# A change to a kernel

A Trainium2 kernel in raw Bass. Each change is traced through the code before it is run; then its result is given, and at the end why.

## The inputs

From the reference program:

~~~python
kernel_name = 'mk_sandwich_d2_jaxref_r8_62d920'
~~~

The reference program's inputs, by name, type and shape:

~~~text
L0_attn_x: float32 [2, 1024, 512]
L0_attn_w1: float32 [512, 512]
L0_attn_w2: float32 [512, 512]
L0_attn_b2: float32 [512]
L0_attn_sparse_mask: float32 [512, 512]
L0_ffn_gate_q: int32 [1376, 512]
L0_ffn_gate_scale: float32 [1376]
L0_ffn_gate_A: float32 [512, 32]
L0_ffn_gate_B: float32 [32, 1376]
L0_ffn_up_q: int32 [1376, 512]
L0_ffn_up_scale: float32 [1376]
L0_ffn_up_A: float32 [512, 32]
L0_ffn_up_B: float32 [32, 1376]
L0_ffn_down_q: int32 [512, 1376]
L0_ffn_down_scale: float32 [512]
L0_ffn_down_A: float32 [1376, 32]
L0_ffn_down_B: float32 [32, 512]
L1_attn_wq: float32 [512, 512]
L1_attn_wk: float32 [128, 512]
L1_attn_wv: float32 [128, 512]
L1_attn_wo: float32 [512, 512]
L1_ffn_A: float32 [8, 16, 512]
L1_ffn_B: float32 [8, 512, 16]
L1_ffn_Wr: float32 [8, 512]
L1_ffn_br: float32 [8]
~~~

## The kernel

This version passes the check below. Parts that the changes do not touch are left out, as marked.

~~~python
from contextlib import ExitStack
import numpy as np
import concourse.bass as bass
from concourse import mybir
F32 = mybir.dt.float32
BF16 = mybir.dt.bfloat16
F16 = mybir.dt.float16
I32 = mybir.dt.int32
ALU = mybir.AluOpType
ACT = mybir.ActivationFunctionType
AXX = mybir.AxisListType.X
ds = bass.ds
P = 128
BATCH, SEQ, D = 2, 1024, 512
TILES = BATCH * SEQ // P
SEQ_TILES = SEQ // P
DC = D // P
INNER = 1376
IT = (INNER + P - 1) // P
I_LAST = INNER - (IT - 1) * P
RANK = 32
Q_ZERO, Q_STEP, LR_SCALE = 7.5, 0.005, 0.02
HEADS, KV, HD = 32, 8, 16
GQ = HEADS // KV
CHUNK = 16
# ... lines 26 to 43 stand in the diff
SLOT = IT * D
UPQ_AT, DOWNQ_AT, GATEQ_AT = REG, REG + SLOT, REG + 2 * SLOT
WD_AT, HT_AT, WQKV_AT = DOWNQ_AT, UPQ_AT, GATEQ_AT
WU_AT = GATEQ_AT + 3 * DC * D
WG_AT = WU_AT + DC * INNER // 2
ATTN0_AT = WG_AT + DC * INNER // 2
GATE_LOW_AT = ATTN0_AT + DC * D
UP_LOW_AT = GATE_LOW_AT + INNER // 2
# ... lines 52 to 59 left out
ARENA = 53100
class Count:
    def __init__(self, sem):
        self.sem, self.total, self.base, self.n = sem, 0, 0, 0
    def enter(self, i, per):
        self.base, self.n, self.per = i * per + self.total, 0, per
    def leave(self, turns):
        assert self.n == self.per, (self.n, self.per)
        self.total += turns * self.per
        self.base, self.n = self.total, 0
    def settle(self):
        self.total, self.base, self.n = self.base + self.n, self.base + self.n, 0
    def mark(self, ins):
        ins.then_inc(self.sem, 1)
        self.n += 1
    def wait(self, eng):
        eng.wait_ge(self.sem, self.base + self.n)
    def wait_apart(self, eng, turnstile):
        self.wait(eng)
        eng.sem_inc(turnstile, 1)
class Mem:
    def __init__(self, nc, ctx):
        self.nc, self.ctx = nc, ctx
        self.arena = ctx.enter_context(nc.sbuf_tensor("arena", [P, ARENA], F32))
        self.banks = [ctx.enter_context(nc.psum_tensor(f"bank{i}", [P, 512], F32)) for i in range(8)]
        self.turnstile, self.last_in = self.sem("turnstile"), self.sem("last_in")
        c = CONST_AT
        self.ident = self.f32(c, P); c += P
        self.causal = self.bf16(c, P); c += P // 2
# ... lines 89 to 94 stand in the diff
        self.sin = self.f32(c, SEQ_TILES * HD); c += SEQ_TILES * HD
        self.eps = self.f32(c, TILES); c += TILES
        self.half = self.f32(c, TILES); c += TILES
# ... lines 98 to 106 left out
        self.rs = [self.f32(c + i, 1) for i in range(2)]; c += 2
        self.ms = [self.f32(c + i, 1) for i in range(2)]; c += 2
# ... lines 109 to 115 stand in the diff
        return self.arena[:, at:at + (n + 1) // 2].bitcast(BF16)[:, 0:n]
    def f16(self, at, n):
        return self.arena[:, at:at + (n + 1) // 2].bitcast(F16)[:, 0:n]
# ... lines 119 to 124 left out
        def take(n, dtype=F32):
            words = n if dtype == F32 else (n + 1) // 2
            view = {F32: self.f32, BF16: self.bf16, F16: self.f16}[dtype](place[0], n)
            place[0] += words
            assert place[0] <= limit, place[0]
            return view
# ... lines 131 to 133 left out
def rstd_all(pool, m, seq, a=0, b=TILES):
    mv = m.mv_next.rearrange("p (t s) -> p t s", s=2)[:, a:b]
    rstd, shift, scaled_mean = m.rstd[:, a:b], m.shift[:, a:b], m.ve16[:, a:b]
    seq.mark(pool.tensor_tensor(out=rstd, in0=mv[:, :, 1], in1=m.eps[:, a:b], op=ALU.add))
    seq.wait(pool)
    seq.mark(pool.tensor_tensor(out=shift, in0=rstd, in1=m.half[:, a:b], op=ALU.pow))
    seq.wait(pool)
    seq.mark(pool.tensor_copy(rstd, shift))
    seq.wait(pool)
    seq.mark(pool.tensor_tensor(out=scaled_mean, in0=mv[:, :, 0], in1=rstd, op=ALU.mult))
    seq.wait(pool)
    return pool.tensor_tensor(out=shift, in0=m.zero16[:, a:b], in1=scaled_mean, op=ALU.subtract)
def branch_stats(dve, m, seq, p, y):
    seq.mark(dve.bn_stats(out=m.stats[p], in_=y))
    seq.wait_apart(dve, m.turnstile)
    return dve.bn_aggr(out=m.mv[p], in_=m.stats[p])
def branch_rstd(pool, m, seq, p):
    seq.mark(pool.tensor_tensor(out=m.ve[p], in0=m.mv[p][:, 1:2], in1=m.eps[:, 0:1], op=ALU.add))
    seq.wait(pool)
    return pool.tensor_tensor(out=m.rs[p], in0=m.ve[p], in1=m.half[:, 0:1], op=ALU.pow)
def branch_add(dve, m, seq, p, y, tile, last=False):
    x = m.x(tile)
    seq.mark(dve.scalar_tensor_tensor(out=m.ms[p], in0=m.mv[p][:, 0:1], scalar=-1.0, in1=m.rs[p],
                                      op0=ALU.mult, op1=ALU.mult))
    seq.mark(dve.scalar_tensor_tensor(out=x, in0=y, scalar=m.rs[p], in1=x, op0=ALU.mult, op1=ALU.add))
    seq.wait(dve)
    if last:
        return dve.tensor_scalar(out=x, in0=x, scalar1=m.ms[p], scalar2=None, op0=ALU.add)
    seq.mark(dve.tensor_scalar(out=x, in0=x, scalar1=m.ms[p], scalar2=None, op0=ALU.add))
    seq.wait_apart(dve, m.turnstile)
    seq.mark(dve.bn_stats(out=m.stats_x[p], in_=x))
    seq.wait_apart(dve, m.turnstile)
    seq.mark(dve.bn_aggr(out=m.mv_x[p], in_=m.stats_x[p]))
    seq.wait(dve)
# ... lines 168 to 174 left out
def load_gated_weights(sp, m, dram, GB, UB, down_scale):
# ... lines 176 to 182 left out
    sp.dma_start(down_scale, dram["down_scale"].unsqueeze(0).to_broadcast([P, D])).then_inc(m.low_in, 16)
def setup_and_sparse(nc, m, s, dram):
# ... lines 185 to 187 left out
    take = m.taker(WORK, DAT_AT)
    xn, xT, y = [take(D) for _ in range(2)], [take(D) for _ in range(2)], [take(D) for _ in range(Y)]
    cst, st16 = take(6 * P), take(6 * TILES)
# ... lines 191 to 209 left out
    dve_seq, pool_seq = Count(s("a_dve_seq")), Count(s("a_pool_seq"))
    with nc.Block() as block:
        @block.sync
        def _(sp):
            for c in range(DC):
                sp.dma_start(W1[:, c * D:(c + 1) * D], dram["w1"][c * P:(c + 1) * P, :]).then_inc(w_in[c], 16)
                sp.dma_start(W2T[:, c * D:(c + 1) * D], dram["w2T"][c * P:(c + 1) * P, :]).then_inc(w_in[c], 16)
                if c == 0:
                    sp.dma_start(cst, dram["consts"][:, 0:6 * P]).then_inc(consts_in, 16)
# ... lines 219 to 222 left out
            for row in (0, 32, 64):
                sp.dma_start(b2[row:row + 1, :], dram["b2"].rearrange("(a d) -> a d", a=1)).then_inc(b2_in, 16)
# ... lines 225 to 233 left out
        def _(pool):
# ... lines 235 to 238 left out
            pool.memset(ones, 1.0).then_inc(consts_ready, 1)
            pool.wait_ge(consts_in, 16)
# ... lines 241 to 246 stand in the diff
            pool.tensor_copy(m.own_chunk, cst[:, 2 * P:3 * P])
            pool.tensor_copy(m.cos, cst[:, 3 * P:4 * P])
            pool.tensor_copy(m.sin, cst[:, 4 * P:5 * P])
            pool.tensor_copy(m.chunk_before, cst[:, 5 * P:5 * P + CPT])
            pool.tensor_copy(m.chunk_own, cst[:, 5 * P + CPT:5 * P + 2 * CPT])
            for first, end in ((0, 4), (4, TILES)):
                pool.wait_ge(x_stats, end)
                rstd_all(pool, m, pool_seq, first, end).then_inc(rstd_ready, 1)
            two = slice(RANK, 2 * RANK)
            def alone(ins):
                pool_seq.mark(ins)
                pool_seq.wait(pool)
# ... lines 259 to 266 left out
            for u in range(TILES // 2):
                for p in range(2):
                    pool.wait_ge(stats_ready, u * 2 + p + 1)
                    branch_rstd(pool, m, pool_seq, p).then_inc(branch_rstd_ready, 1)
# ... lines 271 to 351 left out
        def _(dve):
# ... lines 353 to 368 left out
            two, three = slice(32, 64), slice(64, 65)
# ... lines 370 to 402 left out
def gated(nc, m, s, dram):
    G = 4
    W = [m.f16(at, DC * INNER) for at in (WG_AT, WU_AT)]
    low = [low_factor(m, at) for at in (GATE_LOW_AT, UP_LOW_AT)]
    both_A = m.f32(BOTH_A_AT, DC * 2 * RANK)
    take = m.taker(WORK, DAT_AT)
    xT, high, rest = take(DC * G * P), take(DC * G * P, F16), take(DC * G * P, F16)
# ... lines 410 to 421 left out
    dve_seq, pool_seq = Count(s("b_dve_seq")), Count(s("b_pool_seq"))
# ... lines 423 to 426 left out
    def rows(i):
# ... lines 428 to 434 left out
    with nc.Block() as block:
# ... lines 436 to 559 left out
        def _(dve):
# ... lines 561 to 579 left out
            def part_h(g, i):
                r = rows(i)
                high, rest = halves_of(HT_AT, i)
                dve.wait_ge(h_high_ready, g * IT + (i + 2))
                dve.tensor_tensor(out=rest[0:r, :], in0=h[i % 2][0:r, :], in1=high[0:r, :], op=ALU.subtract).then_inc(h_rest_ready, 1)
            def group(g, last_group):
                for i in range(IT):
                    r = rows(i)
                    for k, out in enumerate((gate[i % 2], up)):
# ... lines 589 to 593 left out
                        dve.scalar_tensor_tensor(out=out[0:r, :], in0=m.banks[k][0:r, :], scalar=m.scales[0:r, k * IT + i:k * IT + i + 1],
                                                 in1=low_sum[k][0:r, :], op0=ALU.mult, op1=ALU.add).then_inc(combined, 1)
# ... lines 596 to 598 left out
                    dve.tensor_tensor(out=h[i % 2][0:r, :], in0=up[0:r, :],
                                      in1=silu[i % 2][0:r, :], op=ALU.mult).then_inc(h_ready, 1)
# ... lines 601 to 625 left out
            def part_down(i):
                r = rows(i)
                high, rest = halves_of(WD_AT, i)
                dve.wait_ge(wd_high_ready, i + 1)
                dve.tensor_tensor(out=rest[0:r, :], in0=wd[i % 2][0:r, :], in1=high[0:r, :], op=ALU.subtract).then_inc(wd_ready, 1)
# ... lines 631 to 640 left out
        def _(pool):
            rstd_all(pool, m, pool_seq).then_inc(rstd_ready, 1)
            pool_seq.settle()
            def group(g, _):
                pool_seq.enter(g, G)
                for t in range(G):
                    pool.wait_ge(stats_ready, g * G + (t + 1))
                    branch_rstd(pool, m, pool_seq, t % 2).then_inc(branch_rstd_ready, 1)
            over_groups(pool, group)
def project(nc, m, s, dram):
    W = m.f32(WQKV_AT, DC * QKV)
    take = m.taker(WORK, ARENA - SEQ)
# ... lines 653 to 660 stand in the diff
    products, raw_ready, v_ready, spun_ready = s("c_products"), s("c_raw"), s("c_v"), s("c_spun")
    rotated_ready, high_ready, high_rows_ready = s("c_rotated"), s("c_high"), s("c_high_rows")
    rows_ready, rows_out = s("c_rows_ready"), [s(f"c_rows_out{b}") for b in range(2)]
    v_blank, rows_in = s("c_v_blank"), s("c_rows_in")
    dve_seq, pool_seq = Count(s("c_dve_seq")), Count(s("c_pool_seq"))
# ... lines 666 to 672 stand in the diff
        return heads(ap[:, HEADS * HD:QK]).unsqueeze(2).to_broadcast([P, KV, n, HD])
# ... lines 674 to 680 stand in the diff
                    to = dram["rows"][b * KV:(b + 1) * KV].rearrange("k p (t w) -> p k t w", t=SEQ_TILES)[:, :, ds(i, 1), :].squeeze(2)
                    sp.wait_ge(high_rows_ready, k + 1)
                    sp.wait_ge(rows_ready, k + 1)
                    sp.dma_start(to[:, :, 0:GQ * ROWS], q_rows[b].rearrange("p (k w) -> p k w", k=KV)).then_inc(rows_out[b], 16)
                    sp.dma_start(to[:, :, GQ * ROWS:], k_rows[b].rearrange("p (k w) -> p k w", k=KV)).then_inc(rows_out[b], 16)
# ... lines 686 to 715 left out
        def _(act):
# ... lines 717 to 719 left out
            def keep(k, b):
                act.wait_ge(turned, k + 1)
                act.activation(xT[b], m.banks[b][:, :], ACT.Copy).then_inc(xT_ready, 1)
            def evacuate(i, b):
# ... lines 724 to 727 left out
                act.activation(raw[b][:, D:QK], m.banks[4 + b][:, 0:QK - D], ACT.Copy).then_inc(raw_ready, 1)
                v = v_all.rearrange("p (b k t c) -> p b k t c", b=BATCH, k=KV, t=SEQ_TILES)[:, b]
                act.activation(v[:, :, ds(i, 1), 0:HD].squeeze(2), heads(m.banks[4 + b][:, QK - D:QKV - D]), ACT.Copy).then_inc(v_ready, 1)
            def cut(i, b):
                k = i * 2 + b
                act.wait_ge(rotated_ready, k + 3)
# ... lines 734 to 740 stand in the diff
            for b in range(2):
                normed(0, b)
# ... lines 743 to 758 left out
        def _(pool):
            v = v_all.rearrange("p (n c) -> p n c", c=32)
            pool.memset(v[:, :, HD + 1:], 0.0)
            pool.memset(v[:, :, HD:HD + 1], 1.0).then_inc(v_blank, 1)
            rstd_all(pool, m, pool_seq).then_inc(rstd_ready, 1)
            pool.sem_inc(rotated_ready, 2)
            for b in range(2):
                pool.sem_inc(rows_out[b], 32)
            pool_seq.settle()
            with pool.Fori(0, SEQ_TILES) as i:
                for b in range(2):
# ... lines 770 to 772 left out
                    pool.sem_inc(m.turnstile, 1)
                    h = HD // 2
                    for lo, hi in ((0, h), (h, 0)):
                        last = pool.tensor_tensor(out=heads(spun[b])[:, :, lo:lo + h], in0=heads(raw[b])[:, :, hi:hi + h],
                                                  in1=sin[:, :, lo:lo + h].to_broadcast([P, QK // HD, h]), op=ALU.mult)
                    last.then_inc(spun_ready, 1)
        @block.vector
# ... lines 780 to 788 stand in the diff
                    dve.wait_ge(raw_ready, k + 1)
                    dve_seq.mark(dve.tensor_tensor(out=heads(rotated[b]), in0=heads(raw[b]),
                                                   in1=cos.to_broadcast([P, QK // HD, HD]), op=ALU.mult))
                    dve_seq.wait(dve)
                    dve.wait_ge(spun_ready, k + 1)
# ... lines 794 to 815 stand in the diff
    spare = m.taker(LWORK, WO_PARTS_AT)
    N = GQ * P
# ... lines 818 to 844 stand in the diff
    mask_ready, minus_ready = s("d_mask"), s("d_minus")
    mask_turned, mask_kept = s("d_mask_turned"), s("d_mask_kept")
    masked_scored, probs_ready, summed = s("d_masked_scored"), s("d_probs"), s("d_summed")
# ... lines 848 to 859 stand in the diff
    class Step:
        def __init__(self, t, k):
            self.g, self.at, self.k, self.p = t * 2 + k // SEQ_TILES, k % SEQ_TILES, k, k // SEQ_TILES % 2
            self.i = ORDER[self.at]
# ... lines 864 to 870 stand in the diff
        return [st for st in steps if st.exists], Step(t, 2 * u).g, u % 4
    def is_first(g):
        return isinstance(g, int) and g == 0
    def ring_of_score(st, number):
        closes = 0 if is_first(st.g) else min((st.at + 1) // 2, CLOSES) - CLOSES
        return st.g * RING + (score_at[st.at] + number + closes)
    def ring_of_close(g, place):
        last = isinstance(g, int) and g == GROUPS
        return g * RING + ((0 if last else score_at[2 * place + 1]) + place - CLOSES)
    def bank_of_score(st, number):
        closes = 0 if is_first(st.g) else min((st.at + 1) // 2, CLOSES)
        return (score_at[st.at] + number + closes) % 3
    def closed_bank(g, place):
        return ((0 if isinstance(g, int) and g == GROUPS else score_at[2 * place + 1]) + place) % 3
    def stages(t, u):
# ... lines 886 to 892 stand in the diff
            at = min((first + BURST + 1.7) / (len(tiles) + 1.5), 0.985)
# ... lines 894 to 908 stand in the diff
        places = [(starts[max(n - ahead, 0)] / at if front else 0.99, x) for n, x in enumerate(scores)]
# ... lines 910 to 915 left out
    def over_units(eng, body, seq=None, per=0):
        for u in range(4):
            body(0, u)
        if seq:
            seq.settle()
        with eng.Fori(0, GROUPS // 2 - 1) as t:
            if seq:
                seq.enter(t, per)
            for u in range(4, SEQ_TILES + 4):
                body(t, u)
        if seq:
            seq.leave(GROUPS // 2 - 1)
        for u in range(4, SEQ_TILES + 4):
            body(GROUPS // 2 - 1, u)
    with nc.Block() as block:
        @block.sync
        def _(sp):
            def load_rows(g, p):
                sp.dma_start(staged[p], dram["rows"][ds(g, 1)].squeeze(0)).then_inc(staged_in[p], 16)
            def load_v(g, p):
                sp.dma_start(v_staged[p], m.arena[:, ds(g * (SEQ_TILES * 32) + V_AT, SEQ_TILES * 32)]).then_inc(v_in[p], 16)
            def store(g, p):
                sp.wait_ge(reduced, ring_of_close(g + 1, CLOSES - 1) + 4)
                sp.dma_start(m.arena[:, ds(g * (SEQ_TILES * GQ * HD) + O_AT, SEQ_TILES * GQ * HD)], o_staged[p]).then_inc(stored[p], 16)
# ... lines 940 to 952 left out
            for p in range(2):
                sp.wait_ge(stored[p], 16 * (GROUPS // 2 + 1))
        @block.tensor
        def _(pe):
            def turn_q(st):
# ... lines 958 to 964 stand in the diff
                    pe.wait_ge(top_kept, g * TT + half)
                if half == 0:
# ... lines 967 to 998 stand in the diff
                bank = back_bank[u % 2]
# ... lines 1000 to 1008 stand in the diff
                elif extra:
# ... lines 1010 to 1012 left out
            def weigh(tiles):
                done, at = tiles[-1][0], tiles[-1][1]
                pe.wait_ge(probs_ready, done.g * BK + (back_at[done.at] + at + 3))
# ... lines 1016 to 1025 left out
            def close(t, u):
# ... lines 1027 to 1029 left out
                pe.wait_ge(reduced, ring + 1)
                bank = score_bank[closed_bank(g, place)]
                for n, st in enumerate(steps):
                    last = pe.transpose(bank[:, n * P:(n + 1) * P], ot[st.slot], m.ident)
                last.then_inc(scored, 1)
            def body(t, u):
                for stage, st, n in schedule(t, u):
# ... lines 1037 to 1045 left out
                        masked_score(st, n)
                    elif stage == "burst":
# ... lines 1048 to 1053 stand in the diff
                turn_q(Step(0, k))
            over_units(pe, body)
        @block.scalar
        def _(act):
            act.sem_inc(probs_ready, 2)
# ... lines 1059 to 1074 stand in the diff
                act.wait_ge(summed, st.g * BK + (u + 1))
                act.activation(probs[u % PROBS], back_bank[u % 2][:, :], ACT.Exp, scale=float(HD) ** -0.5).then_inc(probs_ready, 1)
            def keep_sums(st):
                act.wait_ge(summed, st.g * BK + (back_at[st.at + 1] + PROBS))
                act.activation(ot[st.slot], sums[st.k % 2], ACT.Copy).then_inc(ot_ready, 1)
            def body(t, u):
# ... lines 1081 to 1093 left out
            for k in range(2):
                keep_q(Step(0, k))
# ... lines 1096 to 1101 stand in the diff
                steps, g, place = closing(t, u)
                n, inv = len(steps), inverse[place]
                dve.wait_ge(scored, ring_of_close(g, place) + 1)
# ... lines 1105 to 1108 left out
                dve_seq.wait(dve)
# ... lines 1110 to 1114 left out
                last.then_inc(reduced, 1)
            def choose(front):
                p, p4 = front.k % 2, front.k % 4
                i = front.i
                n = (i + 1) * CPT
# ... lines 1120 to 1175 stand in the diff
                for st in front[:1]:
                    choose(st)
                if closing(t, u)[0]:
# ... lines 1179 to 1214 stand in the diff
                    for h in range(GQ):
                        last = pool.tensor_scalar(out=chunk_diag[st.slot][:, h * P:(h + 1) * P], in0=m.ident_bf,
                                                  scalar1=own_dropped[p4][:, h:h + 1], scalar2=NEG, op0=ALU.mult, op1=ALU.mult)
                    last.then_inc(diag_ready, 1)
# ... lines 1219 to 1233 stand in the diff
    sp.dma_start(m.f32(LBT_AT, D), dram["lora_BT"]).then_inc(m.last_in, 16)
    sp.dma_start(m.f32(BR_AT, LORA_H)[0:1, :], dram["br"].rearrange("(a h) -> a h", a=1)).then_inc(m.last_in, 16)
LAST_LOADS = 4
# ... lines 1237 to 1243 left out
WO_UNIT = 64.0
def output_weights(m):
    n = DC * D
    return m.f32(WOT_AT, n), m.f16(WO_PARTS_AT, n), m.f16(WO_PARTS_AT + n // 2, n)
def output_and_routed(nc, m, s, dram):
    (_, wo_high, wo_rest), low_w = output_weights(m), m.f32(LOWW_AT, DC * LOW_N)
    LR = LORA_H * LORA_R
    take = m.taker(LWORK, WO_PARTS_AT)
    two = lambda n: [take(n) for _ in range(2)]
# ... lines 1253 to 1256 left out
    ls, lsT, e, score = two(P), two(P), two(LORA_H), two(LORA_H)
    peak, total, share = two(1), two(1), two(1)
# ... lines 1259 to 1269 left out
    dve_seq, pool_seq = Count(s("e_dve_seq")), Count(s("e_pool_seq"))
# ... lines 1271 to 1276 left out
    with nc.Block() as block:
        @block.sync
        def _(sp):
            def gather(k):
# ... lines 1281 to 1283 left out
                sp.dma_start(o_tile[k % 2].rearrange("p (k c) -> p k c", k=KV), o_all[:, b, :, t, :]).then_inc(gathered[k % 2], 16)
# ... lines 1285 to 1296 left out
        def _(pe):
# ... lines 1298 to 1322 left out
            def low(k):
# ... lines 1324 to 1326 left out
                bank = low_bank[k % 2]
# ... lines 1328 to 1395 left out
        def _(dve):
# ... lines 1397 to 1410 left out
            def shares(k):
# ... lines 1412 to 1417 left out
                dve.tensor_tensor(out=ls[p].rearrange("p (h r) -> p h r", h=LORA_H), in0=low_bank[p][:, 0:LR].rearrange("p (h r) -> p h r", h=LORA_H),
                                  in1=score[p].unsqueeze(2).to_broadcast([P, LORA_H, LORA_R]), op=ALU.mult).then_inc(ls_ready, 1)
            keep_o_rest(0)
            for k in rounds():
                if holds(k - LAG_LS):
                    n = k - LAG_LS
                    dve.wait_ge(low_made, n + 1)
                    dve.tensor_reduce(out=peak[n % 2], in_=low_bank[n % 2][:, LR:LOW_N], axis=AXX, op=ALU.max, negate=True).then_inc(peak_ready, 1)
# ... lines 1426 to 1438 left out
        def _(pool):
            def root(c, k):
# ... lines 1441 to 1443 left out
                pool_seq.wait(pool)
                pool_seq.mark(pool.tensor_tensor(out=rstd[c][p], in0=var[c][p], in1=m.half[:, 0:1], op=ALU.pow))
                pool_seq.wait(pool)
                pool_seq.mark(pool.tensor_tensor(out=mean[c][p], in0=mv[c][p][:, 0:1], in1=rstd[c][p], op=ALU.mult))
                pool_seq.wait(pool)
                pool.tensor_tensor(out=shift[c][p], in0=m.zero16[:, 0:1], in1=mean[c][p], op=ALU.subtract).then_inc(rstd_ready[c], 1)
# ... lines 1450 to 1454 left out
            pool_seq.wait(pool)
# ... lines 1456 to 1469 left out
def shape_constants():
    c = np.zeros((P, 6 * P), np.float32)
    row, col = np.arange(P)[:, None], np.arange(P)[None, :]
# ... lines 1473 to 1479 left out
    sin[:, :HD // 2] *= -1
    lay = lambda t: t.reshape(SEQ_TILES, P, HD).transpose(1, 0, 2).reshape(P, SEQ_TILES * HD)
# ... lines 1482 to 1494 stand in the diff
          "br": "L1_ffn_br"}
def rows_by_chunk(a):
# ... lines 1497 to 1510 left out
def kernel(**inputs):
# ... lines 1512 to 1514 left out
    consts, key_rows = shape_constants()
    arrays = {"consts": consts, "key_rows": key_rows}
    arrays |= {short: np.ascontiguousarray(inputs[name]) for short, name in _NAMES.items()}
    arrays["x"] = arrays["x"].reshape(BATCH * SEQ, D)
    turned = turned_weights({name: np.asarray(a) for name, a in inputs.items() if name.startswith("L")})
# ... lines 1520 to 1526 stand in the diff
    return r.results[0]["out"].reshape(BATCH, SEQ, D)
~~~

## The check

Each version is built for the chip and then run in the instruction-level simulator with its race detector on. The run must end, and the outputs must be finite and agree with the reference within bounds. A version can fail by a data race, a semaphore race, a deadlock, NaN or inf, wrong values, a read of memory that it has not written, or a refusal by the build. The simulator fills memory that was never written with NaN and refuses most reads of bytes that still belong to an earlier tile.

## Change 1, to the kernel above

~~~diff
--- before.py
+++ after.py
@@ -26,18 +26,21 @@
 CPT = P // CHUNK
 TOPK = 8
 PARTS = 3
-ROWS = 6 * HD
+TERMS = 3
+ROWS = TERMS * HD
+MASK_AT = 64
 LORA_H, LORA_R = 8, 16
 EPS = 1e-5
 NEG = -float(2.0 ** 100)
+DROP = -60000.0
 TAKEN = 3e38
 QK = (HEADS + KV) * HD
 QKV = QK + KV * HD
 GROUPS = BATCH * KV
 ST_TILE = (GQ + 1) * ROWS
 ST_W = SEQ_TILES * ST_TILE
-MASK_ROWS = 3 * CPT + PARTS
-KROWS = ROWS + MASK_ROWS
+MASK_ROWS = (SEQ_TILES - 2) * CPT + 1
+KROWS = MASK_AT + MASK_ROWS
 X_AT = 0
 CONST_AT = X_AT + TILES * D
 REG = CONST_AT + 1152
@@ -89,6 +92,7 @@
         self.own_chunk = self.bf16(c, P); c += P // 2
         self.ident_bf = self.bf16(c, P); c += P // 2
         self.ident4 = self.bf16(c, 4 * P); c += 2 * P
+        self.ident_half = self.f16(c, P); c += P // 2
         self.chunk_before = self.f32(c, CPT); c += CPT
         self.chunk_own = self.f32(c, CPT); c += CPT
         self.cos = self.f32(c, SEQ_TILES * HD); c += SEQ_TILES * HD
@@ -109,7 +113,7 @@
         self.stats_x = [self.f32(c + 6 * i, 6) for i in range(2)]; c += 12
         self.mv_x = [self.f32(c + 2 * i, 2) for i in range(2)]; c += 4
         assert c <= REG, c - CONST_AT
-        self.key_aug = [self.bf16(ARENA - (2 - i) * SEQ // 2, SEQ) for i in range(2)]
+        self.key_aug = [self.f16(ARENA - (2 - i) * SEQ // 2, SEQ) for i in range(2)]
     def f32(self, at, n):
         return self.arena[:, at:at + n]
     def bf16(self, at, n):
@@ -241,6 +245,7 @@
             pool.wait_ge(consts_ready, 1)
             pool.tensor_copy(m.ident, cst[:, 0:P]).then_inc(consts_ready, 1)
             pool.tensor_copy(m.ident_bf, cst[:, 0:P])
+            pool.tensor_copy(m.ident_half, cst[:, 0:P])
             for h in range(4):
                 pool.tensor_copy(m.ident4[:, h * P:(h + 1) * P], cst[:, 0:P])
             pool.tensor_copy(m.causal, cst[:, P:2 * P])
@@ -653,8 +658,8 @@
     xn, xT = [take(D) for _ in range(2)], [take(D) for _ in range(2)]
     raw, spun = [take(QK) for _ in range(2)], [take(QK) for _ in range(2)]
     rotated = [take(QK) for _ in range(2)]
-    part = [[take(QK, BF16) for _ in range(PARTS)] for _ in range(2)]
-    q_rows, k_rows = [take(HEADS * ROWS, BF16) for _ in range(2)], [take(KV * ROWS, BF16) for _ in range(2)]
+    part = [[take(QK, F16) for _ in range(2)] for _ in range(2)]
+    q_rows, k_rows = [take(HEADS * ROWS, F16) for _ in range(2)], [take(KV * ROWS, F16) for _ in range(2)]
     key_rows = take(SEQ)
     v_all = m.f32(V_AT, GROUPS * SEQ_TILES * 32)
     rstd_ready, xn_ready, turned, xT_ready = s("c_rstd"), s("c_xn"), s("c_turned"), s("c_xT")
@@ -666,7 +671,7 @@
     def heads(ap):
         return ap.rearrange("p (h d) -> p h d", d=HD)
     def slots(ap):
-        return ap.rearrange("p (h r d) -> p h r d", r=6, d=HD)
+        return ap.rearrange("p (h r d) -> p h r d", r=TERMS, d=HD)
     def q_of(ap, n):
         return heads(ap[:, 0:HEADS * HD]).unsqueeze(2).to_broadcast([P, HEADS, n, HD])
     def k_of(ap, n):
@@ -674,7 +679,7 @@
     with nc.Block() as block:
         @block.sync
         def _(sp):
-            sp.dma_start(key_rows[ROWS:KROWS, :], dram["key_rows"]).then_inc(rows_in, 16)
+            sp.dma_start(key_rows[MASK_AT:KROWS, :], dram["key_rows"]).then_inc(rows_in, 16)
             with sp.Fori(0, SEQ_TILES) as i:
                 for b in range(2):
                     k = i * 2 + b
@@ -734,7 +739,7 @@
                 act.activation(part[b][0], rotated[b], ACT.Copy).then_inc(high_ready, 1)
                 act.wait_ge(rows_out[b], i * 32 + 32)
                 act.wait_ge(high_ready, k + 1)
-                act.activation(slots(q_rows[b])[:, :, 0:3, :], q_of(part[b][0], 3), ACT.Copy).then_inc(high_rows_ready, 1)
+                act.activation(slots(q_rows[b])[:, :, 0:2, :], q_of(part[b][0], 2), ACT.Copy).then_inc(high_rows_ready, 1)
             act.sem_inc(v_ready, 2)
             act.wait_ge(rstd_ready, 1)
             act.wait_ge(v_blank, 1)
@@ -780,9 +785,10 @@
         def _(dve):
             dve.wait_ge(rows_in, 16)
             for k in range(2):
-                dve.tensor_copy(m.key_aug[k][ROWS:KROWS, :], key_rows[ROWS:KROWS, :])
+                dve.memset(m.key_aug[k][32:MASK_AT, :], 0.0)
+                dve.tensor_copy(m.key_aug[k][MASK_AT:KROWS, :], key_rows[MASK_AT:KROWS, :])
             with dve.Fori(0, SEQ_TILES) as i:
-                dve_seq.enter(i, 12)
+                dve_seq.enter(i, 4)
                 cos = m.cos.rearrange("p (t d) -> p t d", d=HD)[:, ds(i, 1), :]
                 for b in range(2):
                     k = i * 2 + b
@@ -794,22 +800,15 @@
                     dve.tensor_tensor(out=rotated[b], in0=rotated[b], in1=spun[b], op=ALU.add).then_inc(rotated_ready, 1)
                 for b in range(2):
                     k = i * 2 + b
-                    high, mid, low = part[b]
+                    high, low = part[b]
                     dve.wait_ge(high_ready, k + 1)
-                    dve_seq.mark(dve.tensor_tensor(out=rotated[b], in0=rotated[b], in1=high, op=ALU.subtract))
-                    dve_seq.wait(dve)
-                    dve_seq.mark(dve.tensor_copy(mid, rotated[b]))
-                    dve_seq.wait(dve)
-                    dve_seq.mark(dve.tensor_tensor(out=low, in0=rotated[b], in1=mid, op=ALU.subtract))
+                    dve_seq.mark(dve.tensor_tensor(out=low, in0=rotated[b], in1=high, op=ALU.subtract))
                     dve.wait_ge(rows_out[b], i * 32 + 32)
                     q, kk = slots(q_rows[b]), slots(k_rows[b])
-                    dve_seq.mark(dve.tensor_copy(kk[:, :, 0:4:3, :], k_of(high, 2)))
-                    dve_seq.mark(dve.tensor_copy(kk[:, :, 5:6, :], k_of(high, 1)))
-                    dve.tensor_copy(kk[:, :, 1:5:3, :], k_of(mid, 2))
-                    dve.tensor_copy(q[:, :, 3:5, :], q_of(mid, 2))
+                    dve.tensor_copy(kk[:, :, 0:3:2, :], k_of(high, 2))
                     dve_seq.wait(dve)
-                    dve.tensor_copy(kk[:, :, 2:3, :], k_of(low, 1))
-                    dve.tensor_copy(q[:, :, 5:6, :], q_of(low, 1)).then_inc(rows_ready, 1)
+                    dve.tensor_copy(kk[:, :, 1:2, :], k_of(low, 1))
+                    dve.tensor_copy(q[:, :, 2:3, :], q_of(low, 1)).then_inc(rows_ready, 1)
             dve_seq.leave(SEQ_TILES)
 def attention(nc, m, s, dram):
     take = m.taker(CWORK, WOT_AT)
@@ -818,27 +817,24 @@
     CLOSES = 3
     BURST, PROBS = 3, 9
     ORDER = [7, 0, 4, 3, 6, 1, 5, 2]
-    query_aug = [take(2 * N if i >= 4 else N, BF16) for i in ORDER]
+    query_aug = [take(N, F16) for _ in ORDER]
     chunk_diag = [take(N, BF16) for _ in ORDER]
-    staged = [take(ST_W, BF16) for _ in range(2)]
+    staged = [take(ST_W, F16) for _ in range(2)]
     v_staged = [spare(SEQ_TILES * 32) for _ in range(2)]
     probs = [take(N) for _ in range(PROBS)]
-    W = [take(GQ * 2 * (MASK_ROWS + 1), BF16) for _ in range(SEQ_TILES)]
+    W = [take(GQ * (MASK_ROWS + 1), F16) for _ in range(SEQ_TILES)]
     cmax = [take(GQ * 64) for _ in range(2)]
     left = [take(GQ * 64) for _ in range(2)]
     top = [take(GQ * TOPK) for _ in range(4)]
     own = [spare(GQ * CPT) for _ in range(4)]
     own_dropped = [take(GQ) for _ in range(4)]
-    minus = [take(GQ) for _ in range(2)]
-    minus_rest = [take(GQ) for _ in range(2)]
     ot = [spare(P) for _ in ORDER]
     inverse = [take(4 * GQ) for _ in range(CLOSES)]
     o_staged = [spare(SEQ_TILES * GQ * HD) for _ in range(2)]
-    neg_one, one_row = take(GQ), take(GQ)
+    neg_one = take(GQ)
     key_aug = m.key_aug
     score_bank, back_bank, turn_bank = m.banks[0:3], m.banks[3:5], m.banks[5]
     sums = [m.banks[6 + i][:, 0:P] for i in range(2)]
-    turn_bf = turn_bank[:, :].bitcast(BF16)
     staged_in, v_in, stored = ([s(f"d_{name}{p}") for p in range(2)] for name in ("staged", "v_in", "stored"))
     top_turned, top_kept = s("d_top_turned"), s("d_top_kept")
     scored, reduced = s("d_scored"), s("d_reduced")
@@ -848,12 +844,17 @@
     ot_ready = s("d_ot")
     w_blank, top_ready, own_ready, diag_ready = s("d_w_blank"), s("d_top"), s("d_own"), s("d_diag")
     wo_parted = s("d_wo_parted")
-    dve_seq, pool_seq = Count(s("d_dve_seq")), Count(s("d_pool_seq"))
-    halves = [1 if (i + 1) * P <= 512 else 2 for i in range(SEQ_TILES)]
-    score_at = [GQ * sum(halves[i] for i in ORDER[:n]) for n in range(SEQ_TILES + 1)]
+    query_blank = s("d_query_blank")
+    dve_seq = Count(s("d_dve_seq"))
     back_at = [sum(i + 1 for i in ORDER[:n]) for n in range(SEQ_TILES + 1)]
+    score_at = back_at
     drops_at = [sum(i >= 2 for i in ORDER[:n]) for n in range(SEQ_TILES)]
     SC, BK, TT = score_at[-1], back_at[-1], SEQ_TILES + 2
+    def pieces(i, m):
+        L = (i + 1) * P
+        return [(h, max(m * N - h * L, 0), min((m + 1) * N - h * L, L)) for h in range(GQ) if h * L < (m + 1) * N and (h + 1) * L > m * N]
+    def last_bank(i, h):
+        return ((h + 1) * (i + 1) * P - 1) // N
     RING = SC + CLOSES
     assert RING % 3 == 0 and BK % PROBS == 0 and BK % 2 == 0
     PAIR = 2 * SEQ_TILES
@@ -864,7 +865,6 @@
             self.n, self.q = t * PAIR + k, t + k // PAIR
             self.exists = not isinstance(t, int) or 0 <= t * PAIR + k < GROUPS * SEQ_TILES
             self.slot = k % SEQ_TILES
-            self.two = self.i >= 4
     def closing(t, u):
         first = {0: 4, 1: 3, 2: 3}.get(u % 4)
         steps = [Step(t, k) for k in range(2 * (u - first), 2 * (u - 2))] if first else []
@@ -886,7 +886,7 @@
         return [[st for st in (Step(t, 2 * (u - n)), Step(t, 2 * (u - n) + 1)) if st.exists] for n in (0, 1, 2, 3, -1)]
     def schedule(t, u):
         front, mid, back, end, after = stages(t, u)
-        scores = [("score", st, n) for st in front for n in range(GQ * halves[st.i])]
+        scores = [("score", st, m) for st in front for m in range(st.i + 1)]
         tiles = [(st, j) for st in back for j in range(st.i + 1)]
         backs = [(n / (len(tiles) + 1.5), ("masked", *tile)) for n, tile in enumerate(tiles)]
         for first in range(0, len(tiles), BURST):
@@ -894,15 +894,14 @@
             backs.append((at, ("burst", tiles[first:first + BURST], 0)))
         backs += [(f, ("sums", st, 0)) for f, st in zip((0.05, 0.12), end)]
         if closing(t, u)[0]:
-            scores.insert(GQ * halves[front[0].i] if front else 0, ("close", None, 0))
+            scores.insert(front[0].i + 1 if front else 0, ("close", None, 0))
         ahead, choice = 1, 1.6
         at, starts = 0.0, []
         for kind, st, n in scores:
             starts.append(at)
             if kind == "score":
-                half = n % halves[st.i]
-                at += 0.25 + min((st.i + 1) * P - half * 512, 512) / 1000
-                if n == GQ * halves[st.i] - 1:
+                at += 0.65
+                if n == st.i:
                     at += choice if st.i >= 2 else 0.2
             else:
                 at += 0.5
@@ -958,7 +957,7 @@
                 pe.wait_ge(top_kept, st.g * TT + (2 + st.at))
                 for h in range(GQ):
                     at = st.i * ST_TILE + h * ROWS
-                    last = pe.transpose(turn_bf[0:ROWS, h * P:(h + 1) * P], staged[st.p][:, at:at + ROWS], m.ident_bf)
+                    last = pe.matmul(turn_bank[0:ROWS, h * P:(h + 1) * P], staged[st.p][:, at:at + ROWS], m.ident_half, start=True, stop=True)
                 last.then_inc(top_turned, 1)
             def turn_k(g, p, q, half, first):
                 if not first:
@@ -967,32 +966,30 @@
                     pe.wait_ge(staged_in[p], q * 16 + 16)
                 for c in range(4):
                     at = (half * 4 + c) * ST_TILE + GQ * ROWS
-                    last = pe.transpose(turn_bf[0:ROWS, c * P:(c + 1) * P], staged[p][:, at:at + ROWS], m.ident_bf)
+                    last = pe.matmul(turn_bank[0:ROWS, c * P:(c + 1) * P], staged[p][:, at:at + ROWS], m.ident_half, start=True, stop=True)
                 last.then_inc(top_turned, 1)
             def turn_mask(st):
                 if not (isinstance(st.n, int) and st.n == 0):
                     pe.wait_ge(mask_kept, st.n)
                 pe.wait_ge(minus_ready, st.n + 1)
                 pe.wait_ge(mask_ready, st.n + 1)
-                w = W[st.i].rearrange("p (h f r) -> p h f r", h=GQ, f=2)
+                w = W[st.i].rearrange("p (h r) -> p h r", h=GQ)
                 for h in range(GQ):
-                    for f in range(1 + st.two):
-                        last = pe.transpose(turn_bf[ROWS:KROWS, f * N + h * P:f * N + (h + 1) * P],
-                                            w[:, h, f, 0:MASK_ROWS], m.ident_bf)
+                    last = pe.matmul(turn_bank[MASK_AT:KROWS, h * P:(h + 1) * P], w[:, h, 0:MASK_ROWS], m.ident_half, start=True, stop=True)
                 last.then_inc(mask_turned, 1)
             def score(st, number):
                 ring = ring_of_score(st, number)
-                h, half = divmod(number, halves[st.i])
-                k0, k1 = half * 512, min((st.i + 1) * P, (half + 1) * 512)
                 bank = score_bank[bank_of_score(st, number)]
-                diagonal = k1 == (st.i + 1) * P
-                if h == 0 and half == 0:
+                if number == 0:
                     pe.wait_ge(top_kept, st.g * TT + (3 + st.at))
                 pe.wait_ge(reduced, ring + 1)
-                last = pe.matmul(bank[:, 0:k1 - k0], query_aug[st.slot][0:ROWS, h * P:(h + 1) * P], key_aug[st.p][0:ROWS, k0:k1],
-                                 start=True, stop=not diagonal)
-                if diagonal:
-                    last = pe.matmul(bank[:, k1 - k0 - P:k1 - k0], m.ident_bf, m.causal, start=False, stop=True)
+                for h, k0, k1 in pieces(st.i, number):
+                    at = h * (st.i + 1) * P + k0 - number * N
+                    diagonal = k1 == (st.i + 1) * P
+                    last = pe.matmul(bank[:, at:at + k1 - k0], query_aug[st.slot][0:ROWS, h * P:(h + 1) * P], key_aug[st.p][0:ROWS, k0:k1],
+                                     start=True, stop=not diagonal)
+                    if diagonal:
+                        last = pe.matmul(bank[:, at + k1 - k0 - P:at + k1 - k0], m.ident_bf, m.causal, start=False, stop=True)
                 last.then_inc(scored, 1)
             def masked_score(st, j):
                 u = back_at[st.at] + j
@@ -1000,9 +997,8 @@
                 if j == 0:
                     pe.wait_ge(mask_kept, st.n + 1)
                 pe.wait_ge(probs_ready, st.g * BK + (u + 1))
-                f = int(st.two and j >= 4)
                 extra = j == st.i or (j == st.i - 1 and st.i >= 2)
-                last = pe.matmul(bank[:, :], key_aug[st.p][0:KROWS, j * P:(j + 1) * P], query_aug[st.slot][0:KROWS, f * N:(f + 1) * N],
+                last = pe.matmul(bank[:, :], key_aug[st.p][0:KROWS, j * P:(j + 1) * P], query_aug[st.slot][0:KROWS, :],
                                  start=True, stop=not extra)
                 if j == st.i:
                     last = pe.matmul(bank[:, :], m.causal, m.ident4, start=False, stop=True)
@@ -1048,6 +1044,7 @@
                         weigh(st)
                     elif stage == "close":
                         close(t, u)
+            pe.wait_ge(query_blank, 1)
             turn_k(0, 0, 0, 0, True)
             turn_k(0, 0, 0, 1, False)
             for k in range(2):
@@ -1059,16 +1056,13 @@
             act.sem_inc(ot_ready, 2)
             def keep_k(g, p, half):
                 act.wait_ge(top_turned, g * TT + (half + 1))
-                act.activation(key_aug[p][0:ROWS, half * 512:(half + 1) * 512], turn_bf[0:ROWS, 0:N], ACT.Copy).then_inc(top_kept, 1)
+                act.activation(key_aug[p][0:ROWS, half * 512:(half + 1) * 512], turn_bank[0:ROWS, 0:N], ACT.Copy).then_inc(top_kept, 1)
             def keep_q(st):
                 act.wait_ge(top_turned, st.g * TT + (3 + st.at))
-                if st.two:
-                    act.activation(query_aug[st.slot][0:ROWS, N:2 * N], turn_bf[0:ROWS, 0:N], ACT.Copy)
-                act.activation(query_aug[st.slot][0:ROWS, 0:N], turn_bf[0:ROWS, 0:N], ACT.Copy).then_inc(top_kept, 1)
+                act.activation(query_aug[st.slot][0:ROWS, :], turn_bank[0:ROWS, 0:N], ACT.Copy).then_inc(top_kept, 1)
             def keep_mask(st):
                 act.wait_ge(mask_turned, st.n + 1)
-                n = (1 + st.two) * N
-                act.activation(query_aug[st.slot][ROWS:KROWS, 0:n], turn_bf[ROWS:KROWS, 0:n], ACT.Copy).then_inc(mask_kept, 1)
+                act.activation(query_aug[st.slot][MASK_AT:KROWS, :], turn_bank[MASK_AT:KROWS, 0:N], ACT.Copy).then_inc(mask_kept, 1)
             def exponent(st, j):
                 u = back_at[st.at] + j
                 act.wait_ge(masked_scored, st.g * BK + (u + 1))
@@ -1096,6 +1090,9 @@
             over_units(act, body)
         @block.vector
         def _(dve):
+            for slot in range(SEQ_TILES):
+                last = dve.memset(query_aug[slot][32:MASK_AT, :], 0.0)
+            last.then_inc(query_blank, 1)
             dve.sem_inc(reduced, 3)
             dve.wait_ge(w_blank, 1)
             def finish(t, u):
@@ -1120,56 +1117,62 @@
                 cm, lf, tp = cmax[p], left[p], top[p4]
                 if not (isinstance(front.n, int) and front.n < 4):
                     dve.wait_ge(minus_ready, front.n - 3)
-                chunks = lambda x, h: x[:, h * 64:h * 64 + n]
-                def reduce(h):
-                    for half in range(halves[i]):
-                        number = h * halves[i] + half
-                        k0, k1 = half * 512, min((i + 1) * P, (half + 1) * 512)
-                        dve.wait_ge(scored, ring_of_score(front, number) + 1)
-                        dve.tensor_reduce(out=cm[:, h * 64 + k0 // CHUNK:h * 64 + k1 // CHUNK],
-                                          in_=score_bank[bank_of_score(front, number)][:, 0:k1 - k0].rearrange("p (c d) -> p c d", d=CHUNK),
-                                          axis=AXX, op=ALU.max).then_inc(reduced, 1)
+                chunks = lambda x, h: x[:, h * n:(h + 1) * n]
+                def reduce(number):
+                    per = N // CHUNK
+                    dve.wait_ge(scored, ring_of_score(front, number) + 1)
+                    dve.tensor_reduce(out=cm[:, number * per:(number + 1) * per],
+                                      in_=score_bank[bank_of_score(front, number)][:, :].rearrange("p (c d) -> p c d", d=CHUNK),
+                                      axis=AXX, op=ALU.max).then_inc(reduced, 1)
+                def peak(number):
+                    per = GQ // (i + 1)
+                    dve.wait_ge(scored, ring_of_score(front, number) + 1)
+                    dve.tensor_reduce(out=tp.rearrange("p (h c) -> p h c", h=GQ)[:, number * per:(number + 1) * per, 0:1],
+                                      in_=score_bank[bank_of_score(front, number)][:, :].rearrange("p (h d) -> p h d", h=per),
+                                      axis=AXX, op=ALU.max).then_inc(reduced, 1)
                 def best(h):
-                    dve.wait_ge(reduced, ring_of_score(front, (h + 1) * halves[i]) + 3)
+                    dve.wait_ge(reduced, ring_of_score(front, last_bank(i, h) + 1) + 3)
                     dve.sem_inc(m.turnstile, 1)
                     dve_seq.mark(dve.max(out=tp[:, h * TOPK:(h + 1) * TOPK], in_=chunks(cm, h)))
                 def drop(h):
                     dve_seq.mark(dve.match_replace(out=chunks(lf, h), in_to_replace=tp[:, h * TOPK:(h + 1) * TOPK],
                                                    in_values=chunks(cm, h), imm_value=TAKEN))
+                if i < 2:
+                    for number in range(i + 1):
+                        peak(number)
+                    dve.wait_ge(reduced, ring_of_score(front, i + 1) + 3)
+                    dve.sem_inc(top_ready, 1)
+                    dve.sem_inc(mask_ready, 1)
+                    return
+                for number in range(i + 1):
+                    reduce(number)
+                    for h in range(GQ):
+                        if last_bank(i, h) == number - 1:
+                            best(h)
                 for h in range(GQ):
-                    reduce(h)
-                    if h >= 1:
-                        best(h - 1)
-                best(GQ - 1)
+                    if last_bank(i, h) == i:
+                        best(h)
                 dve_seq.wait(dve)
                 dve.sem_inc(top_ready, 1)
-                if i < 2:
-                    dve.sem_inc(mask_ready, 1)
-                    return
                 for h in range(GQ):
                     drop(h)
                 dve_seq.wait(dve)
-                w = W[i].rearrange("p (h f r) -> p h f r", h=GQ, f=2)
-                lh = lf.rearrange("p (h c) -> p h c", h=GQ)
+                w = W[i].rearrange("p (h r) -> p h r", h=GQ)
+                lh = lf[:, 0:GQ * n].rearrange("p (h c) -> p h c", h=GQ)
                 near = lh[:, :, (i - 1) * CPT:i * CPT]
                 wide = lambda c: c.unsqueeze(1).to_broadcast([P, GQ, CPT])
                 own3 = own[p4].rearrange("p (h c) -> p h c", h=GQ)
                 dve_seq.mark(dve.scalar_tensor_tensor(out=own3, in0=near, scalar=1e38, in1=wide(m.chunk_own),
                                                       op0=ALU.is_lt, op1=ALU.mult))
-                f, c = ((i - 1) - 1) // 3, ((i - 1) - 1) % 3 * CPT
+                c = (i - 2) * CPT
                 if i >= 3:
-                    a = min(i - 2, 3) * CPT
-                    dve.tensor_scalar(out=w[:, :, 0, 0:a], in0=lh[:, :, CPT:CPT + a], scalar1=1e38, scalar2=NEG,
-                                      op0=ALU.is_lt, op1=ALU.mult)
-                if i >= 6:
-                    a = (i - 5) * CPT
-                    dve.tensor_scalar(out=w[:, :, 1, 0:a], in0=lh[:, :, 4 * CPT:4 * CPT + a], scalar1=1e38, scalar2=NEG,
+                    dve.tensor_scalar(out=w[:, :, 0:c], in0=lh[:, :, CPT:CPT + c], scalar1=1e38, scalar2=DROP,
                                       op0=ALU.is_lt, op1=ALU.mult)
                 dve_seq.wait(dve)
                 if not (isinstance(front.n, int) and front.n < 4):
                     dve.wait_ge(minus_ready, front.n - 2)
                 dve.tensor_reduce(out=own_dropped[p4].unsqueeze(2), in_=own3, axis=AXX, op=ALU.add).then_inc(own_ready, 1)
-                dve.scalar_tensor_tensor(out=w[:, :, f, c:c + CPT], in0=near, scalar=1e38, in1=wide(m.chunk_before),
+                dve.scalar_tensor_tensor(out=w[:, :, c:c + CPT], in0=near, scalar=1e38, in1=wide(m.chunk_before),
                                          op0=ALU.is_lt, op1=ALU.mult).then_inc(mask_ready, 1)
             def body(t, u):
                 front = stages(t, u)[0]
@@ -1179,36 +1182,23 @@
                     finish(t, u)
                 for st in front[1:]:
                     choose(st)
-            over_units(dve, body, dve_seq, PAIR * GQ + 2 * CLOSES + 2 * (SEQ_TILES - 2) * (GQ + 1))
+            over_units(dve, body, dve_seq, 2 * CLOSES + 2 * (SEQ_TILES - 2) * (2 * GQ + 1))
         @block.gpsimd
         def _(pool):
             for i in range(SEQ_TILES):
                 pool.memset(W[i], 0.0)
-            pool.memset(one_row, 1.0)
             pool.memset(neg_one, -1.0).then_inc(w_blank, 1)
             pool.sem_inc(summed, PROBS)
             for p in range(2):
                 pool.sem_inc(stored[p], 16)
             pool.wait_ge(w_blank, 1)
             def mask_parts(st):
-                p, p4 = st.k % 2, st.k % 4
+                p4 = st.k % 4
                 pool.wait_ge(top_ready, st.n + 1)
-                w = W[st.i].rearrange("p (h f r) -> p h f r", h=GQ, f=2)
+                w = W[st.i].rearrange("p (h r) -> p h r", h=GQ)
                 tp = top[p4].rearrange("p (h c) -> p h c", h=GQ)
-                c = 3 * CPT
-                both = lambda x: x.unsqueeze(2).unsqueeze(3).to_broadcast([P, GQ, 2, 1])
-                slot = lambda n: w[:, :, :, c + n:c + n + 1]
-                one = lambda n: w[:, :, 0, c + n:c + n + 1]
-                mi, re = minus[p].unsqueeze(2), minus_rest[p].unsqueeze(2)
-                minus1 = neg_one.unsqueeze(2)
-                pool_seq.mark(pool.tensor_tensor(out=mi, in0=tp[:, :, 0:1], in1=minus1, op=ALU.mult))
-                pool_seq.mark(pool.tensor_tensor(out=slot(0), in0=both(tp[:, :, 0]), in1=both(neg_one), op=ALU.mult))
-                pool_seq.wait(pool)
-                pool_seq.mark(pool.tensor_tensor(out=re, in0=mi, in1=one(0), op=ALU.subtract))
-                pool_seq.wait(pool)
-                pool_seq.mark(pool.tensor_tensor(out=slot(1), in0=both(minus_rest[p]), in1=both(one_row), op=ALU.mult))
-                pool_seq.wait(pool)
-                pool.tensor_tensor(out=slot(2), in0=both(minus_rest[p]), in1=w[:, :, :, c + 1:c + 2], op=ALU.subtract).then_inc(minus_ready, 1)
+                pool.tensor_tensor(out=w[:, :, MASK_ROWS - 1:MASK_ROWS], in0=tp[:, :, 0:1], in1=neg_one.unsqueeze(2),
+                                   op=ALU.mult).then_inc(minus_ready, 1)
                 if st.i >= 2:
                     pool.wait_ge(own_ready, st.g * (SEQ_TILES - 2) + (drops_at[st.at] + 1))
                     pool.sem_inc(m.turnstile, 1)
@@ -1219,15 +1209,15 @@
             def body(t, u):
                 for st in stages(t, u)[0]:
                     mask_parts(st)
-            over_units(pool, body, pool_seq, PAIR * 4)
+            over_units(pool, body)
             wo, wo_high, wo_rest = output_weights(m)
             pool.wait_ge(m.last_in, 16 * LAST_LOADS)
-            pool_seq.mark(pool.tensor_scalar(out=wo, in0=wo, scalar1=WO_UNIT, scalar2=None, op0=ALU.mult))
-            pool_seq.wait(pool)
-            pool_seq.mark(pool.tensor_copy(wo_high, wo))
-            pool_seq.wait(pool)
+            pool.tensor_scalar(out=wo, in0=wo, scalar1=WO_UNIT, scalar2=None, op0=ALU.mult).then_inc(wo_parted, 1)
+            pool.wait_ge(wo_parted, 1)
+            pool.tensor_copy(wo_high, wo).then_inc(wo_parted, 1)
+            pool.wait_ge(wo_parted, 2)
             pool.tensor_tensor(out=wo_rest, in0=wo, in1=wo_high, op=ALU.subtract).then_inc(wo_parted, 1)
-            pool.wait_ge(wo_parted, 1)
+            pool.wait_ge(wo_parted, 3)
 def load_last_weights(sp, m, dram):
     sp.dma_start(m.f32(WOT_AT, DC * D), dram["woT"]).then_inc(m.last_in, 16)
     sp.dma_start(m.f32(LOWW_AT, DC * LOW_N), dram["low_w"]).then_inc(m.last_in, 16)
@@ -1482,13 +1472,13 @@
     c[:, 3 * P:4 * P] = lay(np.cos(emb).astype(np.float32))
     c[:, 4 * P:5 * P] = lay(sin)
     ch = np.arange(CPT)[None, :]
-    c[:, 5 * P:5 * P + CPT] = np.where(ch < row // CHUNK, np.float32(NEG), np.float32(0))
+    c[:, 5 * P:5 * P + CPT] = np.where(ch < row // CHUNK, np.float32(DROP), np.float32(0))
     c[:, 5 * P + CPT:5 * P + 2 * CPT] = ch == row // CHUNK
     k = np.zeros((MASK_ROWS, SEQ), np.float32)
     for j in range(1, SEQ_TILES - 1):
         for ch in range(CPT):
-            k[(j - 1) % 3 * CPT + ch, j * P + ch * CHUNK:j * P + (ch + 1) * CHUNK] = 1
-    k[3 * CPT:, :] = 1
+            k[(j - 1) * CPT + ch, j * P + ch * CHUNK:j * P + (ch + 1) * CHUNK] = 1
+    k[MASK_ROWS - 1:, :] = 1
     return c, k
 _NAMES = {"x": "L0_attn_x", "w1": "L0_attn_w1", "b2": "L0_attn_b2", "mask": "L0_attn_sparse_mask",
           "gate_B": "L0_ffn_gate_B", "up_B": "L0_ffn_up_B", "down_scale": "L0_ffn_down_scale", "down_B": "L0_ffn_down_B",
@@ -1520,7 +1510,7 @@
     arrays |= {name: np.ascontiguousarray(a) for name, a in turned.items()}
     dram = {n: nc.dram_tensor(f"in_{n}", a.shape, mybir.dt.from_np(a.dtype), kind="ExternalInput").ap()
             for n, a in arrays.items()}
-    dram["rows"] = nc.dram_tensor("qk_rows", (GROUPS, P, ST_W), BF16).ap()
+    dram["rows"] = nc.dram_tensor("qk_rows", (GROUPS, P, ST_W), F16).ap()
     dram["out"] = nc.dram_tensor("out", (BATCH * SEQ, D), F32, kind="ExternalOutput").ap()
     program(nc, dram)
     r = run_bass_kernel_spmd(nc, [{f"in_{n}": a for n, a in arrays.items()}], core_ids=[0])
~~~

### Trace

1. The diff, in order.
- Constants: TERMS=3, ROWS=48, MASK_AT=64, MASK_ROWS=6*8+1=49, KROWS=113, DROP=-60000.
- `Mem`: `ident_half` (64 words) added; `key_aug` becomes F16. Pool fills `ident_half`.
- `project`: two F16 parts, rows of three terms, DMA and copies at partitions 64:113, memset of 32:64, `enter(i, 4)`.
- `attention` buffers: one-width F16 `query_aug`, `W` of 50 per head, no `minus`, `minus_rest`, `one_row`, `turn_bf`; `query_blank` added; `score_at = back_at`.
- Scheduling: i+1 scores per step, heads packed into banks.
- PE: transposes become matmuls by `ident_half` into fp32 `turn_bank`; score pieces; one masked score form.
- ACT: `keep_k`, `keep_q`, `keep_mask` read fp32.
- DVE: `peak` for i<2, packed `reduce`/`best`, one drop write, new total.
- Pool: one op for the peak row; `wo_parted` counts to 3.
- Host: mask rows, DROP, F16 rows tensor.

2. Const space. Printed pieces: ident 128, causal 64, own_chunk 64, ident_bf 64, ident4 256, ident_half 64, chunk pair 16, cos and sin 256, eps and half 32: 944. The tail rs, ms, stats_x, mv_x adds 20. That leaves 188 words for lines 98 to 106, which are left out, so the total cannot be formed. Names seen there (zero16, mv_next, rstd, shift, ve16, scales, stats, mv, ve) come to about 136 if sized as used. A margin seems likely but is not proved.

3. Terms in `project`. q slots 0:2 hold high and slot 2 low; k slots 0 and 2 (`0:3:2`) hold high and slot 1 low. The dot product gives hh + hl + lh, leaving roughly 22 bits. All three slots of both tensors are written before `rows_ready` and `high_rows_ready`. `low` is marked, and `dve_seq.wait` precedes its copies. Marks per trip: one product for each b, one subtraction for each b, 4; the old count was 2+10=12. `rotated[b]` is now only read by the subtraction. ACT's rewrite of `part[b][0]` waits for `rotated_ready` k+3, which follows DVE's reads of the previous trip. Closed.

4. Rows 48:64, never written by transposes: who fills them before `masked_score` reads 0:KROWS? In `key_aug`, the memset on 32:64 in `project`; in `query_aug`, eight memsets on 32:64. ACT later writes 0:48, overlapping at 32:48. Order: the last memset increments `query_blank`; `pe.wait_ge(query_blank, 1)` precedes `turn_k`, and ACT waits on `top_turned`. The memsets are one strict FIFO queue, as the Trainium skill's PSUM page says of VectorE. `key_aug` is separated by the block's end. Starts at 32 and 64 with 32 and 49 partitions stay inside the quadrants from their start. Closed.

5. `turn_bank`. Four outputs of 128 fp32 columns are 2048 bytes, exactly a bank. `turn_q` writes partitions 0:48, quadrants 0 and 1; `turn_mask` writes 64:113, quadrants 2 and 3. Could `keep_mask` collide with `turn_q`? The Trainium skill's PSUM page states that different quadrants of one bank run clean. Within each half, `top_kept` and `mask_kept` guard reuse. Both matmul operands are F16 with K=128, the output is fp32, and values pass exactly through the identity.

6. Packed scores and `first_mm`. i=2: L=384. Bank 0 takes h0 0:384 and h1 0:128; bank 1 takes h1 128:384 and h2 0:256; bank 2 takes h2 256:384 and h3 0:384. The diagonal's 128 columns always lie in the last piece, since all cuts are multiples of 128. Each piece starts, accumulates its diagonal at once, and only then does the next piece clear the bits. The Trainium skill's PSUM page says only bits are cleared, not data, so closed groups keep their sums. Each bank ends with 512 columns written; i=7 fills 8 banks.

7. Ring. SC=36, RING=39, divisible by 3. g=0 uses rings 0..35; g=1 starts at 39-3=36; its at=0 has i=7, rings 36..43; close 0 is 39+8+0-3=44; at=1 has closes 1, ring 45. `scores.insert(front[0].i + 1, ...)` matches. Reuse: ring r waits `reduced` ≥ r+1, the value after ring r-3 is reduced with the initial 3. The last group's closes are 312-3+place, also consecutive. Closed.

8. `choose`. For i=2, `reduce(0)` writes cm 0:32; n=24, so head 0 is 0:24 with last_bank 0; `best(0)` follows `reduce(1)` and waits for ring+1+3, met by `reduce(0)`. Heads 2 and 3 have last_bank 2, done in the final loop. For i=7, columns reach 256, the size of `cmax`. Marks: 12 steps times 9 plus 6, equal to the new expression; i<2 marks none.

9. i<2. `peak` views a bank as 4x128 (i=0) or 2x256 (i=1) and writes `tp` column 0 only; pool reads only `0:1`. Could `sem_inc(mask_ready, 1)` overtake the previous step's unwaited increment? The wait on `reduced` covers later DVE peaks, and the queue completes in order. Closed.

10. `W` mask columns. For i=7, columns 0:40 take tiles 1..5 and 40:48 tile 6; the host sets ones at (j-1)*8 for the same tiles. Column 48 is the peak, matched by host row 48 of ones. For j=i, rows (i-1)*8 onward meet columns never written after the memset, zero. DROP fits f16; times 0.25 gives exp 0. Rounding `-peak` to f16 shifts a whole query row, which normalisation cancels.

11. Pool. The one op needs `top_ready`, and `minus_ready` follows it. `own_dropped[p4]` reuse waits for n-3's op, behind n-4's diagonal work with the same partitions per core. `top[p4]` waits for n-4's read. The removed `pool_seq` waits guarded only removed intermediate values. In the tail, each `wo` step is followed by a wait for its count, 1, 2, 3. W reuse is ordered after PE through `scored`.

12. Weighing. The riskiest new access is the read of rows 48:64, closed by the memsets and `query_blank`; next is bank packing, closed by immediate diagonal accumulation. What remains is the unseen const total and the accuracy of selection with three terms. The forecast is that the version passes.

Verdict before the run: it passes the check (chance of passing: 80 in 100).

### Result

The version passed the check.

## Why change 1 passed

A near version read memory that it had not written, or went out of bounds:

~~~text
RuntimeError: Attempt to read data for sbuf tensor arena (id: 6) accessed memory that's partially uninitialized
~~~

From that version to this one:

~~~diff
--- before.py
+++ after.py
@@ -844,4 +844,5 @@
     ot_ready = s("d_ot")
     w_blank, top_ready, own_ready, diag_ready = s("d_w_blank"), s("d_top"), s("d_own"), s("d_diag")
+    wo_parted = s("d_wo_parted")
     query_blank = s("d_query_blank")
     dve_seq = Count(s("d_dve_seq"))
@@ -1210,4 +1211,12 @@
                     mask_parts(st)
             over_units(pool, body)
+            wo, wo_high, wo_rest = output_weights(m)
+            pool.wait_ge(m.last_in, 16 * LAST_LOADS)
+            pool.tensor_scalar(out=wo, in0=wo, scalar1=WO_UNIT, scalar2=None, op0=ALU.mult).then_inc(wo_parted, 1)
+            pool.wait_ge(wo_parted, 1)
+            pool.tensor_copy(wo_high, wo).then_inc(wo_parted, 1)
+            pool.wait_ge(wo_parted, 2)
+            pool.tensor_tensor(out=wo_rest, in0=wo, in1=wo_high, op=ALU.subtract).then_inc(wo_parted, 1)
+            pool.wait_ge(wo_parted, 3)
 def load_last_weights(sp, m, dram):
     sp.dma_start(m.f32(WOT_AT, DC * D), dram["woT"]).then_inc(m.last_in, 16)
~~~

The easily broken place is the handoff of the output weights. `output_and_routed` takes `wo_high` and `wo_rest` from `output_weights(m)`, and the only printed writers are the Pool operations after `over_units(pool, body)`. This change rewrites them without `pool_seq`. `tensor_scalar` scales `wo`; `pool.wait_ge(wo_parted, 1)` precedes `tensor_copy(wo_high, wo)`; `pool.wait_ge(wo_parted, 2)` precedes the subtraction. `pool.wait_ge(wo_parted, 3)` covers the last write. All three increments come from this chain, the second and third each issued after a wait on the previous one, so each threshold has one meaning.

The near version has neither the semaphore nor these operations, the only lines that differ. `load_last_weights` still loads the raw fp32 matrix at `WOT_AT`, but nothing printed fills the two F16 halves at `WO_PARTS_AT`. The message reports a read of `arena` that is "partially uninitialized"; the reader is likely the output projection, whose lines are left out. The deciding rule, that never-written memory may as a rule not be read, comes from the message and the stated check.

The new padding rows need writers too: the memsets on `32:MASK_AT` fill rows 48 to 63 of `key_aug` and `query_aug`, and `pe.wait_ge(query_blank, 1)` orders the latter before the PE's work. No run shows their removal.

On a chip. No chip run of this version is shown, and a pass in the simulator leaves that open.

The trace in hindsight. The forecast was right. Step 11 closed the near version's fault with the counts 1, 2, 3; step 12 ranked other accesses above it.

Step 7, "312-3+place": GROUPS is 16 and RING is 39, so it is 624-3+place, 621 to 623, following the last score ring 620.

Step 10, "For j=i, rows (i-1)*8 onward meet columns never written": at i=7 that is row 48, the written peak. Tile 7 has no drop rows because the host loop ends at j=6.

Step 11, "guarded only removed intermediate values": two removed waits ordered `wo` and `wo_high`; `wo_parted` 1 and 2 replace them.

Step 2 rested on left-out lines; the pass settles its space doubt and, for the tested inputs, step 12's accuracy doubt.

To carry over. When a change rewrites a tail that prepares data for a later block, check that each buffer the later block takes still has a writer, and that a final wait, if there is one, asks for no more than the new number of increments.
